# A change to a kernel

A Trainium2 kernel in raw Bass. Each change is traced through the code before it is run; then its result is given, and at the end why.

## The inputs

From the reference program:

~~~python
kernel_name = 'mk_decoder_postln_d4_seqx_r8_d1dc69'
~~~

The reference program's inputs, by name, type and shape:

~~~text
x: float32 [8, 128, 128]
ctx_1024: float32 [8, 128, 128]
mask_Bx1xSxS2_bk1: bool [8, 1, 128, 128]
L0_attn_Wk: float32 [128, 128]
L0_attn_Wv: float32 [128, 128]
L0_attn_Wr: float32 [128, 128]
L0_attn_time_decay: float32 [128]
L0_attn_time_first: float32 [128]
L0_xattn_gamma_media: float32 [128]
L0_xattn_beta_media: float32 [128]
L0_xattn_gamma_lat: float32 [128]
L0_xattn_beta_lat: float32 [128]
L0_xattn_Wq: float32 [128, 1024]
L0_xattn_bq: float32 [1024]
L0_xattn_Wkv: float32 [128, 2048]
L0_xattn_bkv: float32 [2048]
L0_xattn_Wo: float32 [1024, 128]
L0_xattn_bo: float32 [128]
L0_ffn_router_w: float32 [8, 128]
L0_ffn_w13: float32 [8, 128, 512]
L0_ffn_w2: float32 [8, 256, 128]
L1_attn_rot_w: float32 [3, 128]
L1_attn_scale: float32 [1]
L1_attn_bias: float32 []
L1_xattn_Wq: float32 [128, 128]
L1_xattn_bq: float32 [128]
L1_xattn_Wk: float32 [128, 128]
L1_xattn_bk: float32 [128]
L1_xattn_Wv: float32 [128, 128]
L1_xattn_bv: float32 [128]
L1_xattn_Wo: float32 [128, 128]
L1_xattn_bo: float32 [128]
L1_ffn_w_gate: float32 [384, 128]
L1_ffn_w_up: float32 [384, 128]
L1_ffn_w_down: float32 [128, 384]
L2_attn_mix_k: float32 [1, 1, 128]
L2_attn_mix_v: float32 [1, 1, 128]
L2_attn_mix_r: float32 [1, 1, 128]
L2_attn_W_key: float32 [128, 128]
L2_attn_W_value: float32 [128, 128]
L2_attn_W_receptance: float32 [128, 128]
L2_attn_W_output: float32 [128, 128]
L2_attn_time_decay: float32 [16]
L2_attn_time_first: float32 [16]
L2_xattn_wq: float32 [128, 128]
L2_xattn_bq: float32 [128]
L2_xattn_wk: float32 [128, 128]
L2_xattn_bk: float32 [128]
L2_xattn_wv: float32 [128, 128]
L2_xattn_bv: float32 [128]
L2_xattn_wo: float32 [128, 128]
L2_xattn_bo: float32 [128]
L2_ffn_ln1_w: float32 [128]
L2_ffn_ln2_w: float32 [128]
L2_ffn_wq: float32 [128, 128]
L2_ffn_wk: float32 [128, 64]
L2_ffn_wv: float32 [128, 64]
L2_ffn_wo: float32 [128, 128]
L2_ffn_router_w: float32 [128, 8]
L2_ffn_w_gate: float32 [8, 128, 448]
L2_ffn_w_up: float32 [8, 128, 448]
L2_ffn_w_down: float32 [8, 448, 128]
L3_attn_A_log: float32 [64]
L3_attn_WB: float32 [64, 128]
L3_attn_WC: float32 [128, 64]
L3_attn_D: float32 [128]
L3_attn_Wg: float32 [64, 128]
L3_attn_bg: float32 [64]
L3_attn_Wout: float32 [128, 128]
L3_attn_bout: float32 [128]
L3_attn_gamma: float32 [128]
L3_attn_beta: float32 [128]
L3_ffn_router_w: float32 [160, 128]
L3_ffn_expert_bias: float32 [160]
L3_ffn_w_gate: float32 [160, 64, 128]
L3_ffn_w_down: float32 [160, 128, 64]
L3_ffn_w_gate_shared: float32 [64, 128]
L3_ffn_w_down_shared: float32 [128, 64]
~~~

## The kernel

This version passes the check below. Parts that the changes do not touch are left out, as marked.

~~~python
from contextlib import ExitStack
import concourse.bass as bass
from concourse import mybir
F32 = mybir.dt.float32
F32R = mybir.dt.float32r
BF16 = mybir.dt.bfloat16
U8 = mybir.dt.uint8
U32 = mybir.dt.uint32
I32 = mybir.dt.int32
ALU = mybir.AluOpType
ACT = mybir.ActivationFunctionType
AX = mybir.AxisListType
P = 128
B = 8
T = B * P
HALF = T // 2
HB = B // 2
NH, HD = 16, 8
ROWG = 4
GH = NH // ROWG
XH = 8
E = 8
NE, TOPK = 160, 8
GROUPS, CHUNKS = 10, 8
SLOTS = 4
LEAD = 2
EPS = 1e-5
VAR_DOWN = 2.0 ** -64
NB = 2 * T // P + E - 1
ROUND = 1.5 * 2.0 ** 23
QMAX = 32767.0
NEG = -1e15
PACK = [
    ("center", P), ("mean", P), ("ident", P),
    ("l0_wk", P), ("l0_wr", P), ("l0_wv", P), ("l0_td", 1),
    ("x0_wq", XH * P), ("x0_wk", XH * P), ("x0_wv", XH * P), ("x0_wo", XH * P),
    ("x0_bq", XH), ("x0_bv", XH), ("x0_bo", 1), ("x0_gm", 1), ("x0_bm", 1), ("x0_gl", 1), ("x0_bl", 1),
    ("m0_router", E),
    ("l1_rc", 3), ("l1_rs", 3), ("l1_scale", 1), ("l1_bias", 1), ("swap", P),
    ("headmask", GH), ("x1_wq", P), ("x1_wk", P), ("x1_wv", P), ("x1_wo", P),
    ("x1_bq", 1), ("x1_bk", 1), ("x1_bv", 1), ("x1_bo", 1),
    ("f1_gate", 3 * P), ("f1_up", 3 * P), ("f1_down", 3 * P),
    ("l2_mk", 1), ("l2_mv", 1), ("l2_mr", 1), ("l2_td", 1), ("l2_tf", 1),
    ("l2_wk", P), ("l2_wv", P), ("l2_wr", P), ("l2_wo", P), ("l2_gather", 2 * P - NH), ("l2_spread", B * P), ("l2_tdh", 1), ("l2_tfh", 1),
# ... lines 45 to 51 stand in the diff
]
PACK_AT = {}
PACK_COLS = 0
for _name, _cols in PACK:
    PACK_AT[_name] = (PACK_COLS, _cols)
    PACK_COLS += _cols
PIECES = ["x0_wq", "m0_router", "headmask", "l2_mk", "f2_ln1", None]
PIECE_ENDS = [PACK_AT[n][0] if n else PACK_COLS for n in PIECES]
M0_CH, M0_ROWS = 2, 128
M2_HID, M2_CH, M2_ROWS = 448, 4, 112
M2_COLS = 2 * M2_HID + M2_CH * P
# ... lines 63 to 69 stand in the diff
RING = 1408
ARENA = 27792
PARTS = 9600
PARTS_COLS = 4 * RING + 6 * T + 4 * HALF
def program(nc, xT_in, ctxT_in, ctx_in, mask_in, pack_in, sel8_in, count_in, empty_in, caus_in, identb_in,
            m0_up_in, m0_down_in, m2_in, m3_in, out):
    ctx = ExitStack()
    slots_x = nc.dram_tensor("slots_x", (SLOT_ROWS, ROW), F32, kind="Internal").ap()
    slots_y = nc.dram_tensor("slots_y", (2 * T + SLOT_ROWS, P), F32, kind="Internal").ap()
    m3_comb = nc.dram_tensor("m3_comb", (NE, T), F32, kind="Internal").ap()
    with ctx:
        def sb(name, shape, dt=F32):
            return ctx.enter_context(nc.sbuf_tensor(name, shape, dt))
        sems = {}
        def S(name):
            if name not in sems:
                sems[name] = ctx.enter_context(nc.semaphore(name))
            return sems[name]
        ps = ctx.enter_context(nc.psum_tensor("ps", [P, 8, 512], F32))
        pack = sb("pack", [P, PACK_COLS])
        def W(name, lo=0, n=None):
            at, cols = PACK_AT[name]
            return pack[:, at + lo:at + (cols if n is None else lo + n)]
        xT = sb("xT", [P, T])
        ctxT = sb("ctxT", [P, T])
        ctx_tm = sb("ctx_tm", [P, T])
        mask8 = sb("mask8", [P, T], U8)
        maskb = sb("maskb", [P, T], BF16)
        caus = sb("caus", [P, P], BF16)
        identb = sb("identb", [P, P], BF16)
        sel8 = sb("sel8", [P, E * P], BF16)
        upto = sb("upto", [P, 2, P], BF16)
        hsum = sb("hsum", [P, T])
        sq = sb("sq", [P, T])
        rstd = sb("rstd", [P, T])
        small = sb("small", [P, 64])
        eps5 = small[:, 0:1]
        eps6 = small[:, 1:2]
        eps_down = small[:, 54:55]
# ... lines 109 to 113 left out
        with ExitStack() as overlaid:
            overlaid.enter_context(nc.sbuf_tensor("below_parts", [P, PARTS], F32))
            parts = overlaid.enter_context(nc.sbuf_tensor("parts", [P, PARTS_COLS], F32R))
        arena = sb("arena", [P, ARENA])
        def A(lo, *shape):
            n = 1
            for s in shape:
                n *= s
            v = arena[:, lo:lo + n]
            if len(shape) == 2:
                v = v.rearrange("p (a b) -> p a b", a=shape[0])
            elif len(shape) == 3:
                v = v.rearrange("p (a b c) -> p a b c", a=shape[0], b=shape[1])
            elif len(shape) == 4:
                v = v.rearrange("p (a b c d) -> p a b c d", a=shape[0], b=shape[1], c=shape[2])
            return v
# ... lines 130 to 136 left out
            def link(ins):
                count[0] += 1
                ins.then_inc(S(name), 1)
                eng.wait_ge(S(name), count[0])
# ... lines 141 to 243 left out
        m_lg = A(0, B, E)
        m_e = A(64, B, E)
        m_mx = A(128, B)
        m_top = A(192, B, E)
        m_left = A(256, B, E)
        m_w = A(1280, B, E)
        m_s = A(1344, B)
        m_z = A(1352, B)
        m_d = A(1360, B)
        m_parts = A(1408, B * P // 2).bitcast(BF16).rearrange("p (b c) -> p b c", b=B)
        m_wT = A(1920, T // 2).bitcast(BF16)
        m_sg = A(2432, 2, HALF)
        zeros = sb("zeros", [P, HALF], BF16)
        def parts_of(lo, n, cols):
            return parts[:, lo:lo + n * cols].rearrange("p (a b) -> p a b", a=n)
        m_wh, m_wl = parts_of(0, 2, RING), parts_of(2 * RING, 2, RING)
        m_xh, m_xl = parts[:, 4 * RING:4 * RING + T], parts[:, 4 * RING + T:4 * RING + 2 * T]
        m_xwh, m_xwl = parts_of(4 * RING + 2 * T, 2, T), parts_of(4 * RING + 4 * T, 2, T)
        m_hh, m_hl = parts_of(4 * RING + 6 * T, 2, HALF), parts_of(4 * RING + 6 * T + 2 * HALF, 2, HALF)
        m_x2 = A(8576, T)
        s_w = A(9600, E, M2_COLS)
        s_wflat = A(9600, E * M2_COLS)
        s_xs = A(20864, NB, ROW)
        s_to = A(20864, NB * ROW).bitcast(U32).rearrange("p (j c) -> p j c", j=NB)
        s_rows = A(23936, 2, B, ROW)
        s_dest = A(23936, 2 * B * ROW).bitcast(U32).rearrange("p (k b c) -> p k b c", k=2, b=B)
        s_yab = A(23936, 2, B, P)
        s_h = A(3456, 2, M2_HID)
        s_hT = A(4352, 2, HALF)
        s_xT = A(5376, 2, P)
        s_mask = A(5632, (B + 1) * E // 2).bitcast(BF16)
        s_v = A(5696, B, E)
        s_t = A(5760, B, E)
        s_mx = A(5824, B)
        s_sum = A(5832, B)
        s_nb = A(5840, E)
        s_end = A(5848, E)
        s_begin = A(5856, E)
        s_wk = A(5864, 2, B)
# ... lines 283 to 289 stand in the diff
        g_n = small[:, 14:17]
        g_n2 = small[:, 17:20]
        g_a = small[:, 20:21]
        g_b = small[:, 21:22]
        g_rot = A(19584, 3, P)
        g_t = A(19968, 3, P)
        g_q = A(20352, T)
        g_k = A(21376, T)
        g_v = A(22400, B, P)
        g_z = A(23424, B, P)
        g_pt = A(24448, B, P)
        g_av = A(25472, B, P)
        g_sq = A(26496, B, P)
        g_mx = A(27520, B)
        g_sm = A(27528, B)
        g_rc = A(27536, B)
        g_in = A(27544, B)
        q_w = A(25024, 36, 32)
        q_wT = A(26176, 9, P)
        q_ab = A(27328, 36)
        q_sc = A(27364, 36)
        q_inv = A(27400, 36)
        q_part = A(0, 2, 6)
        q_x = A(2432, T)
        q_up = A(3456, 3 * T)
        q_gate = A(6528, 3 * T)
        q_sig = A(9600, 3 * T)
        q_col = small[:, 24:29]
        q_s = small[:, 32:37]
        q_i = small[:, 40:45]
        ones1 = sb("ones1", [1, P])
        ones8 = sb("ones8", [P, GH, 4 * HD])
        q_top = sb("q_top", [1, 8])
        ones8_flat = ones8[:, :, :].rearrange("p a b -> p (a b)")
        r_prev = A(19584, B, P)
        r_ekv = A(19584, T)
        r_diff = A(20608, T)
        r_den = A(20608, P)
        r_k = A(21632, T)
        r_v = A(22656, T)
        r_r = A(23680, T)
        r_sig = r_r
        r_ek = A(24704, T)
        r_sa = A(25728, B, P + 1)
        r_sb = A(26760, P + 1)
        r_dec = small[:, 48:49]
        r_u = small[:, 49:50]
        r_e = small[:, 50:51]
        h_dec, h_u, h_e = small[:, 22:23], small[:, 23:24], small[:, 29:30]
        r_now = sb("r_now", [P, 2, P])
        s_sig = A(0, T)
        s_u = A(1024, T)
        s_st = A(2048, T)
        s_hn = A(4096, T)
        s_a = small[:, 51:52]
        d_r = A(0, T)
        d_s = A(1024, T)
        d_w = small[:, 52:53]
        d_e = small[:, 53:54]
        e_a = A(0, T)
        t_p = A(0, B, NE)
        t_rep = A(1280, B, NE)
        t_top = A(2560, B, TOPK)
        t_s = A(2624, B)
        t_w = A(2688, B, NE)
        t_scaled = A(3968, B, NE)
        t_rows = A(5248, T)
        t_last = A(6272, T)
        t_sg = A(23424, 2, HALF)
        t_sh = A(24448, T)
        t_c = A(0, SLOTS, T)
        def bankb(n):
            return ps[:, n, :].bitcast(BF16)
        CREDIT = {"a_pt": 1, "m_down": 1}
        def credited(eng, *names):
            for name in names:
                eng.sem_inc(S(name), CREDIT.get(name, 1))
        WAVES, UNITS = 2 * B, (E * 2 * M0_CH, NB)
        LEFT = {"a_kproj": 2, "a_qproj": 2, "a_q_ready": 2, "a_k_ready": 2, "a_kb0": GH, "a_kb1": GH, "a_vproj": 1, "a_v_ready": 1,
                "a_scores": WAVES, "a_mx": WAVES, "a_z": WAVES, "a_p": WAVES, "a_turned": WAVES,
# ... lines 370 to 376 stand in the diff
        def R(t, name):
            return S(RUN[t][0] + name)
        def waits(eng, t):
            kind, run = RUN[t]
            def before(name):
                left = LEFT[kind + name]
                return sum(left[0:run]) if isinstance(left, tuple) else run * left
            return lambda name, v: eng.wait_ge(S(kind + name), v + before(name) + CREDIT.get(kind + name, 0))
        def credited_once(eng, t, *names):
            if RUN[t][1] == 0:
                credited(eng, *(RUN[t][0] + name for name in names))
        def narrow_keys_tensor(pe, t):
            piece(pe, t + "_wk")
            pe.wait_ge(S("ctx_loaded"), 16)
            for p in range(2):
                nc.tensor.matmul(bank(6 + p), W(t + "_wk"), half(ctxT, p), start=True, stop=True).then_inc(R(t, "_kproj"), 1)
        def narrow_values_tensor(pe, t, src, first):
            for b in range(B):
                ins = nc.tensor.matmul(ps[:, first + b // HB, (b % HB) * P:(b % HB + 1) * P], src[:, b * P:(b + 1) * P], W(t + "_wv"),
                                       start=True, stop=True, skip_group_check=True)
            ins.then_inc(R(t, "_vproj"), 1)
        def narrow_tensor(pe, t, qsrc, rope, mask, wo, done="y_ready"):
            wait = waits(pe, t)
            mm = nc.tensor.matmul
            if rope:
                for p in range(2):
                    pe.wait_ge(S("f2_h"), p + 1)
                    for first, names, signal in ((4, ("_wk", "_wkr"), "_kproj"), (0, ("_wq", "_wqr"), "_qproj")):
                        for k, name in enumerate(names):
                            ins = mm(bank(first + 2 * k + p), W(t + name), half(qsrc, p), start=True, stop=True)
                        ins.then_inc(R(t, signal), 1)
                wait("_rope_k", 4)
                narrow_values_tensor(pe, t, qsrc, 6)
            else:
                for p in range(2):
                    mm(bank(2 + p), W(t + "_wq"), half(qsrc, p), start=True, stop=True).then_inc(R(t, "_qproj"), 1)
            def scores(b, v):
                for r in range(2 * v, 2 * v + 2):
# ... lines 415 to 417 left out
                for r in range(2 * v, 2 * v + 2):
                    at = slice(32 * r, 32 * r + 32)
                    ins = mm(bank(r), a_q[at, b * P:(b + 1) * P], a_kb[at, :, b * P:(b + 1) * P],
# ... lines 421 to 428 left out
            def weigh(b):
# ... lines 430 to 432 left out
                for n in range(GH):
                    for r in range(ROWG):
                        at = (b * NH + r * GH + n) * 4 * HD - n * HD
                        mm(ps[32 * r:32 * r + 32, 6 + b % 2, 0:P], a_vflat[:, at:at + 4 * HD], a_pt[:, b % 2, r * GH + n, :],
# ... lines 437 to 512 left out
        def narrow_rope_vector(dve, t):
            wait = waits(dve, t)
            for p in range(2):
                for k, (first, proj, part) in enumerate(((4, "_kproj", "_rope_k"), (0, "_qproj", "_rope_q"))):
                    wait(proj, p + 1)
                    for m, tab in enumerate(("cos", "sin")):
# ... lines 519 to 526 left out
        def narrow_vector(dve, t, meanwhile=None):
            wait = waits(dve, t)
            def maxima(v, w):
                wait("_scores", w + 1)
                sc = ps[:, 2 * v:2 * v + 2, :].rearrange("p a (g k) -> p (a g) k", g=4)
                nc.vector.tensor_reduce(a_mx[:, v], sc, AX.X, ALU.max).then_inc(R(t, "_mx"), 1)
# ... lines 533 to 557 left out
        def input_high(act, t, src, ready):
            for p in range(2):
                ready(p)
                nc.scalar.activation(half(m_xh, p), half(src, p), ACT.Copy).then_inc(R(t, "_xh"), 1)
        def input_low(eng, engine, t, src):
            for p in range(2):
                waits(eng, t)("_xh", p + 1)
                engine.tensor_tensor(half(m_xl, p), half(src, p), half(m_xh, p), ALU.subtract).then_inc(R(t, "_xl"), 1)
        def split_weights(pool, t, slot, areas, count):
            for rows, cols in areas:
                ins = nc.gpsimd.tensor_tensor(m_wh[0:rows, slot, cols], ring[0:rows, slot, cols],
# ... lines 569 to 571 left out
            for rows, cols in areas:
                ins = nc.gpsimd.tensor_tensor(m_wl[0:rows, slot, cols], ring[0:rows, slot, cols], m_wh[0:rows, slot, cols], ALU.subtract)
            ins.then_inc(R(t, "_split"), 1)
# ... lines 575 to 594 left out
        def route_vector(dve, t, zterm, link):
# ... lines 596 to 598 left out
            link(V.tensor_reduce(m_mx, lg, AX.X, ALU.max))
# ... lines 600 to 609 left out
            if zterm:
                link(V.tensor_reduce(m_z, m_e, AX.X, ALU.add))
            link(V.scalar_tensor_tensor(out=m_w, in0=m_left, scalar=1.0, in1=m_e, op0=ALU.is_equal, op1=ALU.mult))
            link(V.tensor_reduce(m_s, m_w, AX.X, ALU.add))
# ... lines 614 to 626 left out
            V.tensor_copy(m_wT, bankb(3)).then_inc(R(t, "_wT"), 1)
        def spread_bank(e, p):
            return 6 if isinstance(e, int) and e == 0 and p == 1 else 7
        def mix_tensor(pe, t, CH, ROWS):
# ... lines 631 to 640 left out
            def weights(slot, at, n, rows=P):
                return m_wh[0:rows, slot, at:at + n], m_wl[0:rows, slot, at:at + n]
            def gate(e, slot, u, n):
                c, p = u // 2, u % 2
                if u == 0:
                    wait("_split", e + 1)
                if not isinstance(n, int) or n >= 1:
                    wait("_silu", n)
                mm3(ps[0:ROWS, 2, :], *weights(slot, c * ROWS, ROWS), half(m_xh, p), half(m_xl, p), True, True).then_inc(R(t, "_gate"), 1)
# ... lines 650 to 679 left out
            wait("_wT", 1)
# ... lines 681 to 767 left out
            split(1, 1)
            with pool.Fori(1, E // 2) as i:
                for slot in range(2):
                    waits(pool, t)("_down", UPE * (2 * i + slot - 1))
                    split(2 * i + slot, slot)
        def mix_load(sp, t, up_in, down_in, CH, ROWS):
            def load(e, slot):
                sp.dma_start(ring[:, slot, 0:2 * CH * ROWS], up_in[bass.ds(e, 1), :, :].rearrange("e p n -> p (e n)")).then_inc(R(t, f"_load{slot}"), 16)
                sp.dma_start(ring[0:ROWS, slot, 2 * CH * ROWS:2 * CH * ROWS + CH * P],
                             down_in[bass.ds(e, 1), :, :].rearrange("e p n -> p (e n)")).then_inc(R(t, f"_load{slot}"), 16)
            load(0, 0)
            load(1, 1)
            with sp.Fori(1, E // 2) as i:
                for slot in range(2):
                    waits(sp, t)("_split", 2 * i + slot - 1)
                    load(2 * i + slot, slot)
        def sorted_load(sp):
            sp.dma_start(slots_x, empty_in).then_inc(R("m2", "_load1"), 16)
            sp.wait_ge(S("f2_attn"), 2)
            for e in range(0, E, 2):
                sp.dma_start(s_w[:, e:e + 2, :], m2_in[e:e + 2].rearrange("e p n -> p e n")).then_inc(R("m2", "_load0"), 16)
            sp.wait_ge(S("s_scattered"), 16 * 2 * B)
            for n in range(len(LOADS) - 1):
                lo, hi = LOADS[n], LOADS[n + 1]
                sp.dma_start(s_xs[:, lo:hi, :], slots_x[1 + P * lo:1 + P * hi, :].rearrange("(j s) c -> s j c", s=P)).then_inc(R("m2", f"_c{n}"), 16)
        def sorted_tables(sp):
            sp.wait_ge(S("s_out"), 16 * NB)
            for p in range(2):
                for k in range(2):
                    lo = T * k + HALF * p
                    sp.dma_start(s_yab[:, k, HB * p:HB * (p + 1), :],
                                 slots_y[lo:lo + HALF, :].rearrange("(b t) f -> t b f", t=P)).then_inc(R("slots", ("_z", "_p")[p]), 16)
        def sorted_gpsimd(pool):
            pool.wait_ge(S("f2_attn"), 2)
            nc.gpsimd.iota(s_dest[:, :, :, P], [[T, 2], [P, B]], channel_multiplier=1).then_inc(R("m2", "_split"), 1)
            waits(pool, "m2")("_split", 1)
            waits(pool, "m2")("_load1", 16)
            waits(pool, "m2")("_parts", 4)
            waits(pool, "m2")("_xh", 2)
# ... lines 807 to 813 stand in the diff
                                             s_xs[:, j, 0:P], None).then_inc(S("s_out"), 16)
        def sorted_tensor(pe):
            mm = nc.tensor.matmul
            for b in range(B):
                ins = mm(ps[:, 2, b * E:(b + 1) * E], m_x2[:, b * P:(b + 1) * P], W("m2_router"), start=True, stop=True, skip_group_check=True)
            ins.then_inc(R("m2", "_logits"), 1)
            for p in range(2):
                for b in range(HB * p, HB * (p + 1)):
                    ins = nc.tensor.transpose(ps[:, 4 + p, (b % HB) * P:(b % HB + 1) * P], m_x2[:, b * P:(b + 1) * P], ident)
                ins.then_inc(R("m2", "_xl"), 1)
            fill(14, 6)
            waits(pe, "m2")("_wh", 2)
            mm(ps[:, 3, 0:(B + 1) * E], upto[:, 0, :], s_mask[:, :], start=True, stop=False, skip_group_check=True)
            for k in range(1, B + 1):
# ... lines 828 to 834 stand in the diff
                if j in LOADS:
                    waits(pe, "m2")(f"_c{LOADS.index(j)}", 16)
                nc.tensor.transpose(ps[:, 4, 0:P], s_xs[:, j, 0:P], ident).then_inc(R("m2", "_xwl"), 1)
            def gate_up(j):
                for k, (name, freed) in enumerate((("_gate", "_silu"), ("_up", "_hid"))):
                    if j >= 2:
                        waits(pe, "m2")(freed, j - 1)
                    mm(ps[:, 2 * k + j % 2, 0:M2_HID], s_xT[:, j % 2, :], s_wflat[:, bass.ds(at[j] + k * M2_HID, M2_HID)],
                       start=True, stop=True).then_inc(R("m2", name), 1)
            def turn_h(j):
                waits(pe, "m2")("_hid", j + 1)
                if j >= 2:
                    waits(pe, "m2")("_hl", j - 1)
                for c in range(M2_CH):
                    ins = nc.tensor.transpose(ps[0:M2_ROWS, 5 + j % 2, c * P:(c + 1) * P], s_h[:, j % 2, c * M2_ROWS:(c + 1) * M2_ROWS], ident)
                ins.then_inc(R("m2", "_hh"), 1)
            def down(j):
                waits(pe, "m2")("_hl", j + 1)
                if j >= 1:
                    waits(pe, "m2")("_xwh", j)
                for c in range(M2_CH):
                    ins = mm(ps[:, 7, 0:P], s_hT[0:M2_ROWS, j % 2, c * P:(c + 1) * P],
                             s_wflat[0:M2_ROWS, bass.ds(at[j] + 2 * M2_HID + c * P, P)], start=(c == 0), stop=(c == M2_CH - 1))
                ins.then_inc(R("m2", "_xw"), 1)
            turn_x(0)
            for j in range(NB + 2):
                if j < NB:
                    waits(pe, "m2")("_spread", j + 1)
                    if j + 1 < NB:
                        turn_x(j + 1)
                    gate_up(j)
                if 1 <= j <= NB:
                    turn_h(j - 1)
                if j >= 2:
                    down(j - 2)
            fill(FILL_TABLE, 6)
            waits(pe, "m2")("_pad", 1)
            for p in range(2):
                waits(pe, "slots")(("_z", "_p")[p], 32)
                for b in range(HB * p, HB * (p + 1)):
                    for k in range(2):
                        ins = mm(ps[:, p, (b % HB) * P:(b % HB + 1) * P], s_yab[:, k, b, :], s_diag[k][:, b, :], start=(k == 0), stop=(k == 1),
                                 skip_group_check=True)
                ins.then_inc(S("y_ready"), 1)
        def sorted_scalar(act):
            waits(act, "m2")("_lg", 1)
            nc.scalar.activation(m_e[:, :, :], m_lg[:, :, :], ACT.Exp).then_inc(R("m2", "_e"), 1)
            for p in range(2):
                waits(act, "m2")("_xl", p + 1)
                for k in range(2):
                    nc.scalar.activation(s_rows[:, k, HB * p:HB * (p + 1), 0:P], bank(4 + p).rearrange("p (b c) -> p b c", b=HB),
                                         ACT.Copy).then_inc(R("m2", "_parts"), 1)
            nc.scalar.preload_act_table(ACT.Silu)
            def take_x(j):
                waits(act, "m2")("_xwl", j + 1)
                if j >= 2:
                    waits(act, "m2")("_up", j - 1)
                nc.scalar.activation(s_xT[:, j % 2, :], ps[:, 4, 0:P], ACT.Copy).then_inc(R("m2", "_spread"), 1)
            def silu(j):
                waits(act, "m2")("_gate", j + 1)
                if j >= 2:
                    waits(act, "m2")("_hid", j - 1)
                nc.scalar.activation(m_sg[:, j % 2, 0:M2_HID], ps[:, j % 2, 0:M2_HID], ACT.Silu).then_inc(R("m2", "_silu"), 1)
            def take_y(j):
                waits(act, "m2")("_xw", j + 1)
                nc.scalar.activation(s_xs[:, j, 0:P], ps[:, 7, 0:P], ACT.Copy).then_inc(R("m2", "_xwh"), 1)
            take_x(0)
            for j in range(NB + 2):
                if j + 1 < NB:
                    take_x(j + 1)
                if j < NB:
                    silu(j)
                if j >= 2:
                    take_y(j - 2)
            log_tables()
# ... lines 910 to 915 stand in the diff
            V.tensor_tensor(m_lg, lg, m_mx.unsqueeze(2).to_broadcast([P, B, E]), ALU.subtract).then_inc(R("m2", "_lg"), 1)
            waits(dve, "m2")("_lg", 1)
            for b in range(B):
                ins = V.max(m_top[:, b, :], m_lg[:, b, :])
            link(ins)
            link(V.memset(m_top[:, :, 2:E], 2.0))
            for b in range(B):
                ins = V.match_replace(m_left[:, b, :], m_top[:, b, :], m_lg[:, b, :], 1.0)
            link(ins)
            V.tensor_scalar(s_mask[:, 0:B * E], m_left.rearrange("p b e -> p (b e)"), 1.0, None, ALU.is_equal).then_inc(R("m2", "_wh"), 1)
            waits(dve, "m2")("_e", 1)
            link(V.scalar_tensor_tensor(out=m_w, in0=m_left, scalar=1.0, in1=m_e, op0=ALU.is_equal, op1=ALU.mult))
            link(V.tensor_reduce(m_s, m_w, AX.X, ALU.add))
            link(V.reciprocal(m_d, m_s))
            link(V.tensor_tensor(m_w, m_w, m_d.unsqueeze(2).to_broadcast([P, B, E]), ALU.mult))
            chosen = s_mask[:, 0:B * E].rearrange("p (b e) -> p b e", b=B)
            waits(dve, "m2")("_wh", 2)
            waits(dve, "m2")("_wturned", 1)
            link(V.tensor_scalar(s_nb, ps[:, 3, B * E:(B + 1) * E], P / 2 - 0.5, 1.0 / P, ALU.add, ALU.mult))
            link(V.tensor_scalar(s_nb, s_nb, ROUND, ROUND, ALU.add, ALU.subtract))
            link(V.tensor_tensor_scan(s_end, ones8[:, 0, 0:1].to_broadcast([P, E]), s_nb, 0.0, ALU.mult, ALU.add))
            link(V.tensor_tensor(s_begin, s_end, s_nb, ALU.subtract))
            link(V.scalar_tensor_tensor(out=s_v, in0=s_begin.unsqueeze(1).to_broadcast([P, B, E]), scalar=float(P),
                                        in1=ps[:, 3, 0:B * E].rearrange("p (b e) -> p b e", b=B), op0=ALU.mult, op1=ALU.add))
            link(V.tensor_tensor(s_v, s_v, chosen, ALU.mult))
            link(V.tensor_reduce(s_mx, s_v, AX.X, ALU.max))
            link(V.tensor_reduce(s_sum, s_v, AX.X, ALU.add))
            V.tensor_copy(s_idx[:, 1, :], s_mx).then_inc(R("m2", "_xh"), 1)
            V.tensor_tensor(s_idx[:, 0, :], s_sum, s_mx, ALU.subtract).then_inc(R("m2", "_xh"), 1)
# ... lines 945 to 951 stand in the diff
                link(V.tensor_tensor(taken, taken, m_w, ALU.mult))
                link(V.tensor_reduce(s_wk[:, k, :], taken, AX.X, ALU.add))
            for k in range(2):
                for b in range(B):
                    ins = V.tensor_scalar(s_diag[k][:, b, :], ident, s_wk[:, k, b:b + 1], None, ALU.mult)
            ins.then_inc(R("m2", "_pad"), 1)
            def hidden(j):
                waits(dve, "m2")("_silu", j + 1)
                waits(dve, "m2")("_up", j + 1)
                if j >= 2:
                    waits(dve, "m2")("_hh", j - 1)
                V.tensor_tensor(s_h[:, j % 2, :], m_sg[:, j % 2, 0:M2_HID], ps[:, 2 + j % 2, 0:M2_HID], ALU.mult).then_inc(R("m2", "_hid"), 1)
            def take_h(j):
                waits(dve, "m2")("_hh", j + 1)
                if j >= 2:
                    waits(dve, "m2")("_xw", j - 1)
                V.tensor_copy(s_hT[0:M2_ROWS, j % 2, :], ps[0:M2_ROWS, 5 + j % 2, :]).then_inc(R("m2", "_hl"), 1)
            for j in range(NB + 1):
                if j < NB:
                    hidden(j)
                if j >= 1:
                    take_h(j - 1)
        SCALE8 = HD ** -0.5
        @block.sync
        def _(sp):
            def load_piece(n):
                lo = PIECE_ENDS[n - 1] if n else 0
                sp.dma_start(pack[:, lo:PIECE_ENDS[n]], pack_in[:, lo:PIECE_ENDS[n]]).then_inc(S(f"pack_{n}"), 16)
            sp.dma_start(xT[:, :], xT_in).then_inc(S("x_loaded"), 16)
            load_piece(0)
            sp.dma_start(ctxT[:, :], ctxT_in).then_inc(S("ctx_loaded"), 16)
            load_piece(1)
            sp.dma_start(identb[:, :], identb_in).then_inc(S("consts"), 16)
            sp.dma_start(sel8[:, :], sel8_in).then_inc(S("consts"), 16)
            sp.dma_start(caus[:, :], caus_in).then_inc(S("consts"), 16)
            sp.dma_start(upto[:, :, :].rearrange("p a k -> p (a k)"), count_in).then_inc(S("consts"), 16)
            load_piece(2)
            sp.dma_start(mask8[:, :], mask_in).then_inc(S("mask_loaded"), 16)
            for n in range(3, len(PIECES)):
# ... lines 991 to 993 left out
            waits(sp, "m0")("_split", E)
# ... lines 995 to 997 left out
            def next_load(n, slot):
                waits(sp, "m3")("_split", n - 1)
# ... lines 1000 to 1012 left out
            waits(sp, "m3")("_wT", 2)
# ... lines 1014 to 1035 left out
        def _(pe):
# ... lines 1037 to 1271 left out
            narrow_tensor(pe, "f2", f_h, True, caus, W("f2_wo"), "f2_attn")
# ... lines 1273 to 1323 left out
            def weights(j, at):
                at += (j % 4) * 2 * P
                return m_wh[:, j // 4, at:at + P], m_wl[:, j // 4, at:at + P]
            def gate(i, j, p, n):
                if j % 4 == 0 and p == 0:
                    wait("_split", 2 * i + j // 4 + 1)
                if not isinstance(n, int) or n >= 2:
                    wait("_hid", n - 1)
                mm3(bank(2 + p), *weights(j, 0), half(m_xh, p), half(m_xl, p), True, True).then_inc(R("m3", "_gate"), 1)
# ... lines 1333 to 1361 left out
            wait("_wT", 1)
# ... lines 1363 to 1555 left out
        def _(dve):
# ... lines 1557 to 1565 left out
            def center_rows(w, dst):
                total = wsum[0:w.shape[0], 0:w.shape[1]]
                link(V.tensor_reduce(total, w, AX.X, ALU.add))
# ... lines 1569 to 1606 left out
            def x_maxima(v, w):
                dve.wait_ge(S("x0_scores"), w + 1)
                V.tensor_reduce(x_nm[:, v], ps[:, 2 * v:2 * v + 2, :].rearrange("p a (h k) -> p (a h) k", h=2), AX.X, ALU.max,
# ... lines 1610 to 1664 left out
            for p in range(2):
# ... lines 1666 to 1669 left out
                link(V.tensor_reduce(mx, z, AX.X, ALU.max))
                V.tensor_tensor(z, z, mx.unsqueeze(2).to_broadcast([P, HB, P]), ALU.subtract).then_inc(S("l1_z"), 1)
            for p in range(2):
                dve.wait_ge(S("l1_e"), p + 1)
                link(V.tensor_reduce(g_sm[:, HB * p:HB * (p + 1)], g_z[:, HB * p:HB * (p + 1), :], AX.X, ALU.add))
                link(V.reciprocal(g_rc[:, HB * p:HB * (p + 1)], g_sm[:, HB * p:HB * (p + 1)]))
            for p in range(2):
# ... lines 1677 to 1682 left out
                link(V.tensor_reduce(g_in[:, HB * p:HB * (p + 1)], s2, AX.X, ALU.add))
# ... lines 1684 to 1695 left out
            def four_bits(b):
                at = PACK_AT["f1_gate"][0]
                wts = pack[:, at:at + 9 * P].rearrange("p (a k) -> p a k", k=32)
                if b == 0:
                    link(V.tensor_reduce(q_ab, wts, AX.X, ALU.max, apply_absolute_value=True))
# ... lines 1701 to 1721 left out
            def over_partitions(n):
                dve.wait_ge(S("f1_colT"), n + 1)
                V.tensor_reduce(q_top[:, n:n + 1], ps[0:1, 2 if n else 0, 0:P], AX.X, ALU.max).then_inc(S("f1_top"), 1)
# ... lines 1725 to 1729 left out
            def largest(n, src):
                return V.tensor_reduce(q_col[:, n:n + 1], src, AX.X, ALU.max, apply_absolute_value=True)
# ... lines 1732 to 1739 left out
            for k, buf in enumerate((q_up, q_gate)):
                for n in range(6):
                    dve.wait_ge(S("f1_up_gate"), 6 * k + n + 1)
                    ins = V.tensor_reduce(q_part[:, k, n:n + 1], buf[:, n * HALF:(n + 1) * HALF], AX.X, ALU.max, apply_absolute_value=True)
# ... lines 1744 to 1853 left out
            link(V.tensor_reduce(t_s, t_top, AX.X, ALU.add))
# ... lines 1855 to 1866 left out
            V.tensor_copy(half(t_rows, 1), bank(5)).then_inc(R("m3", "_wT"), 1)
            V.tensor_copy(half(t_last, 1)[0:NE - P, :], ps[0:NE - P, 7, :]).then_inc(R("m3", "_wT"), 1)
# ... lines 1869 to 1891 left out
            waits(dve, "m3")("_wT", 2)
# ... lines 1893 to 1958 left out
def _pack(i):
    import numpy as np
    f = np.float32
    def rows(w):
        out = np.zeros((P, w.shape[1]), f)
        out[0:w.shape[0]] = w
        return out
    def col(v):
        return rows(v.reshape(-1, 1))
    def doubled(w):
        return np.repeat(w.reshape(P, 8, HD), 2, axis=1).reshape(P, P)
    def swapped(w):
        return w.reshape(P, NH, 2, HD // 2)[:, :, ::-1, :].reshape(P, P)
    by_head = lambda w: w.reshape(P, XH, P)
    turned = lambda w: by_head(w).transpose(2, 1, 0).reshape(P, XH * P)
    n = np.arange(P)
    swap = np.zeros((P, P), f)
    swap[n[0::2], n[1::2]] = 1
    swap[n[1::2], n[0::2]] = -1
    inv_freq = (1.0 / np.power(f(10000.0), np.arange(0, HD, 2, dtype=f) / f(HD), dtype=f)).astype(f)
    ang = np.arange(P, dtype=f)[:, None] * inv_freq[None, :]
    cos = np.tile(np.concatenate([np.cos(ang), np.cos(ang)], 1).T, (NH, 1))
    sin = np.tile(np.concatenate([-np.sin(ang), np.sin(ang)], 1).T, (NH, 1))
    kv = i["L0_xattn_Wkv"]
    rot = i["L1_attn_rot_w"].reshape(3, P // 2, 2)
    natural = lambda w: w.reshape(3, P, P).transpose(1, 0, 2).reshape(P, 3 * P)
    wk2, wv2 = doubled(i["L2_ffn_wk"]), doubled(i["L2_ffn_wv"])
    parts = {
        "center": np.eye(P, dtype=f) - f(1 / P), "mean": np.full((P, P), 1 / P, f), "ident": np.eye(P, dtype=f),
        "l0_wk": i["L0_attn_Wk"].T, "l0_wr": i["L0_attn_Wr"].T, "l0_wv": i["L0_attn_Wv"].T, "l0_td": col(i["L0_attn_time_decay"]),
        "x0_wq": turned(i["L0_xattn_Wq"]), "x0_wk": turned(kv[:, :XH * P]), "x0_wv": turned(kv[:, XH * P:]),
        "x0_wo": i["L0_xattn_Wo"].reshape(XH, P, P).transpose(1, 0, 2).reshape(P, XH * P),
        "x0_bq": i["L0_xattn_bq"].reshape(XH, P).T, "x0_bv": i["L0_xattn_bkv"][XH * P:].reshape(XH, P).T,
        "x0_bo": col(i["L0_xattn_bo"]), "x0_gm": col(i["L0_xattn_gamma_media"]), "x0_bm": col(i["L0_xattn_beta_media"]),
        "x0_gl": col(i["L0_xattn_gamma_lat"]), "x0_bl": col(i["L0_xattn_beta_lat"]),
        "m0_router": i["L0_ffn_router_w"].T,
        "l1_rc": np.repeat(rot[:, :, 0], 2, axis=1).T, "l1_rs": np.repeat(rot[:, :, 1], 2, axis=1).T,
        "l1_scale": np.broadcast_to(i["L1_attn_scale"].reshape(1, 1), (P, 1)),
        "l1_bias": np.broadcast_to(i["L1_attn_bias"].reshape(1, 1), (P, 1)), "swap": swap,
        "headmask": (n[:, None] // HD % GH == n[None, 0:GH]).astype(f),
        "x1_wq": i["L1_xattn_Wq"], "x1_wk": i["L1_xattn_Wk"], "x1_wv": i["L1_xattn_Wv"], "x1_wo": i["L1_xattn_Wo"],
        "x1_bq": col(i["L1_xattn_bq"]), "x1_bk": col(i["L1_xattn_bk"]), "x1_bv": col(i["L1_xattn_bv"]), "x1_bo": col(i["L1_xattn_bo"]),
        "f1_gate": natural(i["L1_ffn_w_gate"]), "f1_up": natural(i["L1_ffn_w_up"]), "f1_down": i["L1_ffn_w_down"],
        "l2_mk": col(i["L2_attn_mix_k"]), "l2_mv": col(i["L2_attn_mix_v"]), "l2_mr": col(i["L2_attn_mix_r"]),
        "l2_td": col(np.repeat(i["L2_attn_time_decay"], HD)), "l2_tf": col(np.repeat(i["L2_attn_time_first"], HD)),
        "l2_wk": i["L2_attn_W_key"].T, "l2_wv": i["L2_attn_W_value"].T, "l2_wr": i["L2_attn_W_receptance"].T, "l2_wo": i["L2_attn_W_output"].T,
        "l2_gather": (P - NH + n[:, None] // HD == np.arange(2 * P - NH)[None, :]).astype(f),
        "l2_spread": (n[:, None] == np.arange(B * P)[None, :] // HD).astype(f),
        "l2_tdh": col(np.tile(i["L2_attn_time_decay"], B)), "l2_tfh": col(np.tile(i["L2_attn_time_first"], B)),
        "x2_wq": i["L2_xattn_wq"].T, "x2_wk": i["L2_xattn_wk"].T, "x2_wv": i["L2_xattn_wv"].T, "x2_wo": i["L2_xattn_wo"].T,
        "x2_bq": col(i["L2_xattn_bq"]), "x2_bk": col(i["L2_xattn_bk"]), "x2_bv": col(i["L2_xattn_bv"]), "x2_bo": col(i["L2_xattn_bo"]),
# ... lines 2010 to 2016 stand in the diff
        "m3_router": i["L3_ffn_router_w"].T, "m3_sgate": i["L3_ffn_w_gate_shared"].T, "m3_sdown": rows(i["L3_ffn_w_down_shared"].T),
        "m3_lead": (n[:, None] == np.arange(LEAD * P)[None, :] // (P // 2)).astype(f),
        "m3_bias": np.broadcast_to(i["L3_ffn_expert_bias"].reshape(1, NE), (P, NE)),
    }
    return np.concatenate([np.asarray(parts[name], f).reshape(P, cols) for name, cols in PACK], axis=1)
def kernel(**inputs):
    import ml_dtypes
    import numpy as np
    import concourse.bacc as bacc
    from concourse.bass_utils import run_bass_kernel_spmd
    i = {k: np.asarray(v) for k, v in inputs.items()}
    bf = ml_dtypes.bfloat16
    feature_major = lambda a: np.ascontiguousarray(a.transpose(2, 0, 1).reshape(P, T))
    token_major = lambda a: np.ascontiguousarray(a.transpose(1, 0, 2).reshape(P, T))
    sel8 = np.zeros((P, E, P), np.float32)
    for e in range(E):
        sel8[3 * e:3 * e + 3, e, :] = 1
    pairs = np.arange(NE // 2).reshape(GROUPS, CHUNKS)
    gate = i["L3_ffn_w_gate"].reshape(NE // 2, P, P).transpose(0, 2, 1)
    down = i["L3_ffn_w_down"].transpose(0, 2, 1).reshape(NE // 2, P, P)
    m3 = np.stack([gate[pairs], down[pairs]], axis=2).reshape(2 * GROUPS, 4, 2, P, P)
    m3 = m3.transpose(0, 3, 1, 2, 4).reshape(2 * GROUPS, P, 1024)
    down2 = i["L2_ffn_w_down"].reshape(E, M2_CH, M2_ROWS, P).transpose(0, 2, 1, 3).reshape(E, M2_ROWS, M2_CH * P)
    down2 = np.concatenate([down2, np.zeros((E, P - M2_ROWS, M2_CH * P), np.float32)], axis=1)
    m2 = np.concatenate([i["L2_ffn_w_gate"], i["L2_ffn_w_up"], down2], axis=2)
    upto = np.stack([np.triu(np.ones((P, P))), np.ones((P, P))], axis=1)
    empty = np.zeros((SLOT_ROWS, ROW), np.float32)
    empty[:, P] = (2 * T + np.arange(SLOT_ROWS)).astype(np.int32).view(np.float32)
    w13, w2 = i["L0_ffn_w13"], i["L0_ffn_w2"]
    chunked = lambda w, ch, rows: w.reshape(E, ch, rows, P).transpose(0, 2, 1, 3).reshape(E, rows, ch * P)
    arrays = {
        "xT_in": feature_major(i["x"]), "ctxT_in": feature_major(i["ctx_1024"]), "ctx_in": token_major(i["ctx_1024"]),
        "mask_in": i["mask_Bx1xSxS2_bk1"].reshape(B, P, P).transpose(1, 0, 2).reshape(P, T),
        "pack_in": _pack(i),
        "sel8_in": sel8.reshape(P, E * P).astype(bf), "count_in": upto.reshape(P, 2 * P).astype(bf), "empty_in": empty,
        "caus_in": np.where(np.tril(np.ones((P, P), bool)), 0.0, -1e30).astype(bf), "identb_in": np.eye(P).astype(bf),
        "m0_up_in": w13, "m0_down_in": chunked(w2, M0_CH, M0_ROWS),
        "m2_in": m2,
        "m3_in": m3,
# ... lines 2056 to 2058 left out
    for name, a in arrays.items():
        arrays[name] = a = np.ascontiguousarray(a)
        args.append(nc.dram_tensor(name, a.shape, mybir.dt.from_np(a.dtype), kind="ExternalInput").ap())
# ... lines 2062 to 2064 left out
    return np.ascontiguousarray(r.results[0]["out"].reshape(P, B, P).transpose(1, 2, 0))
~~~

## The check

Each version is built for the chip and then run in the instruction-level simulator with its race detector on. The run must end, and the outputs must be finite and agree with the reference within bounds. A version can fail by a data race, a semaphore race, a deadlock, NaN or inf, wrong values, a read of memory that it has not written, or a refusal by the build. The simulator fills memory that was never written with NaN and refuses most reads of bytes that still belong to an earlier tile.

## Change 1, to the kernel above

~~~diff
--- before.py
+++ after.py
@@ -45,7 +45,7 @@
     ("x2_wq", P), ("x2_wk", P), ("x2_wv", P), ("x2_wo", P),
     ("x2_bq", 1), ("x2_bk", 1), ("x2_bv", 1), ("x2_bo", 1),
     ("f2_ln1", 1), ("f2_ln2", 1), ("f2_wq", P), ("f2_wqr", P), ("f2_wk", P), ("f2_wkr", P),
-    ("f2_wv", P), ("f2_wo", P), ("m2_router", E), ("m2_block", NB), ("cos", P), ("sin", P),
+    ("f2_wv", P), ("f2_wo", P), ("m2_router", E), ("m2_block", NB), ("m2_octal", NB), ("cos", P), ("sin", P),
     ("l3_alog", 1), ("l3_bg", 1), ("l3_d", 1), ("l3_bout", 1), ("l3_gamma", 1), ("l3_beta", 1),
     ("l3_wb", 64), ("l3_wg", 64), ("l3_wc", P), ("l3_wout", P),
     ("m3_router", NE), ("m3_sgate", 64), ("m3_sdown", P), ("m3_bias", NE), ("m3_lead", LEAD * P),
@@ -63,7 +63,8 @@
 ROW = P + 1
 SLOT_ROWS = 16 * (NB * P // 16 + 1)
 LOADS = (0, 1, 4, 12, NB)
-FILL_SCATTER, FILL_TABLE = 70, 30
+NEARLY = (1, 5)
+FILL_SCATTER, FILL_TABLE = 17, 28
 LAYERS = 12
 FOLDED = (0, 1, 4, 5, 6, 7, 9, 10)
 SUMMED = (2, 3, 8, 11)
@@ -283,7 +284,8 @@
         s_idx = A(5880, 2 * B).bitcast(U32).rearrange("p (k b) -> p k b", k=2)
         s_cmp = A(5896, NB, E)
         s_cnt = A(6080, NB)
-        s_off = A(6104, NB).bitcast(I32)
+        s_packed = A(6104, 24)
+        s_off = A(6128, 3).bitcast(I32)
         s_diag = (A(6528, B, P), A(8576, B, P))
         g_c = small[:, 8:11]
         g_s = small[:, 11:14]
@@ -370,7 +372,7 @@
                 "a_pt": WAVES, "a_weighed": B, "a_rec": B, "a_oT": B, "a_rope_k": 0, "a_rope_q": 0,
                 "m_logits": 1, "m_lg": 1, "m_e": 1, "m_pad": 1, "m_parts": (3, 4), "m_wturned": 1, "m_wT": 1, "m_spread": (2 * E, NB), "m_xw": (2 * E, NB),
                 "m_xwh": (2 * E, NB), "m_xwl": (2 * E, NB),
-                "m_xh": 2, "m_xl": 2, "m_wh": (2 * E, 2), "m_split": (E, 1),
+                "m_xh": 2, "m_xl": 2, "m_wh": (2 * E, 2), "m_split": (E, 2),
                 "m_gate": UNITS, "m_silu": UNITS, "m_up": UNITS, "m_hid": UNITS, "m_hh": UNITS, "m_hl": UNITS, "m_down": (UNITS[0] - 2, 0),
                 "m_load0": (16 * E, 64), "m_load1": (16 * E, 16), **{f"m_c{slot}": (0, 16) for slot in range(SLOTS)}}
         RUN = {"x1": ("a", 0), "x2": ("a", 1), "f2": ("a", 2), "slots": ("a", 3), "m0": ("m", 0), "m2": ("m", 1), "m3": ("m", 2)}
@@ -807,7 +809,8 @@
             for k in range(2):
                 for b in range(B):
                     nc.gpsimd.indirect_dma_start(slots_x, bass.IndirectOffsetOnAxis(ap=s_idx[:, k, b:b + 1], axis=0),
-                                                 s_rows[:, k, b, :], None).then_inc(S("s_scattered"), 16)
+                                                 s_rows[:, k, b, :], None,
+                                                 engine_sem=R("m2", "_split") if (k, b) == NEARLY else None).then_inc(S("s_scattered"), 16)
             for j in range(NB):
                 waits(pool, "m2")("_xwh", j + 1)
                 nc.gpsimd.indirect_dma_start(slots_y, bass.IndirectOffsetOnAxis(ap=s_to[:, j, P:P + 1], axis=0),
@@ -828,7 +831,9 @@
                 ins = mm(ps[:, 3, k * E:(B + 1) * E], upto[:, 1, :], s_mask[:, 0:(B + 1 - k) * E], start=False, stop=(k == B), skip_group_check=True)
             ins.then_inc(R("m2", "_wturned"), 1)
             waits(pe, "m2")("_wT", 1)
-            at = [pe.value_load(s_off[0:1, j:j + 1], min_val=0, max_val=(E - 1) * M2_COLS) for j in range(NB)]
+            octals = [pe.value_load(s_off[0:1, n:n + 1], min_val=0, max_val=2 ** 24 - 1) for n in range(3)]
+            at = [octals[j // 8] // 8 ** (j % 8) % 8 * M2_COLS for j in range(NB)]
+            waits(pe, "m2")("_split", 2)
             fill(FILL_SCATTER, 6)
             waits(pe, "m2")("_load0", 16 * E // 2)
             def turn_x(j):
@@ -910,6 +915,7 @@
         def sorted_vector(dve, link):
             V = nc.vector
             V.memset(s_mask[:, B * E:(B + 1) * E], 0.0).then_inc(R("m2", "_wh"), 1)
+            link(V.memset(s_packed[0:1], 0.0))
             waits(dve, "m2")("_logits", 1)
             lg = ps[:, 2, 0:B * E].rearrange("p (b e) -> p b e", b=B)
             link(V.tensor_reduce(m_mx, lg, AX.X, ALU.max))
@@ -945,7 +951,9 @@
             link(V.tensor_tensor(s_cmp[0:1], s_end[0:1].unsqueeze(1).to_broadcast([1, NB, E]),
                                  W("m2_block")[0:1, :].unsqueeze(2).to_broadcast([1, NB, E]), ALU.is_le))
             link(V.tensor_reduce(s_cnt[0:1], s_cmp[0:1], AX.X, ALU.add))
-            V.tensor_scalar(s_off[0:1], s_cnt[0:1], E - 1.0, float(M2_COLS), ALU.min, ALU.mult).then_inc(R("m2", "_wT"), 1)
+            link(V.scalar_tensor_tensor(out=s_packed[0:1, 0:NB], in0=s_cnt[0:1], scalar=E - 1.0, in1=W("m2_octal")[0:1, :], op0=ALU.min, op1=ALU.mult))
+            link(V.tensor_reduce(s_cnt[0:1, 0:3], s_packed[0:1].rearrange("p (n k) -> p n k", n=3), AX.X, ALU.add))
+            V.tensor_copy(s_off[0:1], s_cnt[0:1, 0:3]).then_inc(R("m2", "_wT"), 1)
             link(V.tensor_tensor(s_t, s_v, s_mx.unsqueeze(2).to_broadcast([P, B, E]), ALU.is_equal))
             link(V.tensor_tensor(s_v, chosen, s_t, ALU.subtract))
             for k, taken in ((1, s_t), (0, s_v)):
@@ -2010,7 +2018,8 @@
         "f2_ln1": col(i["L2_ffn_ln1_w"]), "f2_ln2": col(i["L2_ffn_ln2_w"]),
         "f2_wq": i["L2_ffn_wq"], "f2_wqr": swapped(i["L2_ffn_wq"]),
         "f2_wk": wk2, "f2_wkr": swapped(wk2), "f2_wv": wv2, "f2_wo": i["L2_ffn_wo"],
-        "m2_router": i["L2_ffn_router_w"], "m2_block": np.broadcast_to(np.arange(NB, dtype=f).reshape(1, NB), (P, NB)), "cos": cos, "sin": sin,
+        "m2_router": i["L2_ffn_router_w"], "m2_block": np.broadcast_to(np.arange(NB, dtype=f).reshape(1, NB), (P, NB)),
+        "m2_octal": np.broadcast_to((f(8) ** (np.arange(NB) % 8)).astype(f).reshape(1, NB), (P, NB)), "cos": cos, "sin": sin,
         "l3_alog": col(i["L3_attn_A_log"]), "l3_bg": col(i["L3_attn_bg"]), "l3_d": col(i["L3_attn_D"]), "l3_bout": col(i["L3_attn_bout"]),
         "l3_gamma": col(i["L3_attn_gamma"]), "l3_beta": col(i["L3_attn_beta"]),
         "l3_wb": i["L3_attn_WB"].T, "l3_wg": i["L3_attn_Wg"].T, "l3_wc": rows(i["L3_attn_WC"].T), "l3_wout": i["L3_attn_Wout"].T,
~~~

### Trace

1. The diff, hunk by hunk.
 - PACK gains `("m2_octal", NB)` after `m2_block`: 23 columns, 92 bytes per partition.
 - `NEARLY = (1, 5)` is new; the two fill counts become 17 and 28.
 - `s_packed` takes arena columns 6104 to 6127; `s_off` moves to 6128 to 6130, three int32 words.
 - `LEFT["m_split"]` goes from `(E, 1)` to `(E, 2)`.
 - The scatter with (k, b) = (1, 5) gets `engine_sem=R("m2", "_split")`.
 - TensorE loads three registers, derives 23 offsets from them, and waits for `_split` 2.
 - VectorE clears `s_packed[0:1]` early, then packs, reduces and converts.
 - `_pack` supplies `m2_octal`.

2. Pack layout. NB = 2*1024/128 + 8 - 1 = 23. Could the insertion shift a column that someone finds by a fixed number? `PACK_AT` is rebuilt from the list and `W` goes through it. `_pack` concatenates by `for name, cols in PACK`, with `reshape(P, cols)`; `m2_octal` is broadcast to (128, 23), which fits. The piece boundaries are names: `m2_octal` lies after `f2_ln1`, so it is in the last piece, the same one as `m2_block`. An earlier VectorE instruction in `sorted_vector` reads `W("m2_block")[0:1, :]`, so a wait that covers that read covers the new one, since one DMA and one semaphore bring the whole piece. The growth is 92 bytes, and the full total cannot be formed because lines 109 to 113 are left out.

3. Arena ranges. `s_cmp` is 5896 to 6079, `s_cnt` 6080 to 6102, `s_packed` 6104 to 6127, `s_off` 6128 to 6130, and `s_diag[0]` starts at 6528. `s_xT` ends at 5631. No printed m2 buffer overlaps the new words. The old `s_off` already took 6104 to 6126.

4. The early clear: `link(V.memset(s_packed[0:1], 0.0))` runs before `waits(dve, "m2")("_logits", 1)`. Could it hit words that attention f2 is still reading? It follows `V.memset(s_mask[:, B * E:(B + 1) * E], 0.0)`, which writes columns 5664 to 5667 of the same arena at that point. The definitions of the `a_` buffers and the lines that call `sorted_vector` are left out, so the owner of column 6104 before m2 does not show. The logits read `m_x2`, made from the finished attention, but the printed lines do not show which engine makes it. Nothing printed conflicts; a small residue stays open.

5. The packing on VectorE. The memset covers all 24 words on partition 0. `scalar_tensor_tensor` writes words 0 to 22 as min(cnt, 7) * 8^(j % 8). The reduce views 24 words as 3 by 8, so word 23 is the cleared zero: no unwritten word is read. Both arithmetic instructions are inside `link`, which increments and waits, so the same-engine read-after-write that the Trainium skill's VectorE page calls unsafe is ordered here. The reduce overwrites `s_cnt[0:1, 0:3]`; its former reader, the product, has completed through its `link`. `tensor_copy` reads `s_cnt` after another `link`. No later printed instruction writes `s_cnt`, `s_packed` or `s_off`.

6. Precision. Are the packed numbers exact? With every digit 7 the sum is 8^8 - 1 = 16777215 = 2^24 - 1. Each partial sum is an integer below 2^24, and the Trainium skill's VectorE page puts integer exactness below 2^24 in fp32. The copy to int32 therefore gives the exact number. The third group has seven digits and a zero.
 All operands start on partition 0: no quadrant mismatch between the two SBUF inputs. The reduce output is fp32.

7. The decode: `octals[j // 8] // 8 ** (j % 8) % 8 * M2_COLS`. Power binds first, then left to right: ((octal // 8^k) % 8) * 1408.
 - j = 0: octals[0] // 1 % 8, the lowest digit.
 - j = 11: octals[1] // 512 % 8, digit 3, which was packed with 8^(11 % 8) = 512.
 - j = 22: octals[2] // 262144 % 8, digit 6.
 Each matches the former min(cnt, 7) * 1408. The largest offset is 9856. The gate/up slice with k = 1 ends at 9856 + 896 = 10752, and the last down slice at 9856 + 896 + 384 + 128 = 11264 = E * M2_COLS, exactly the end. `max_val=2 ** 24 - 1` admits the greatest value. Expressions on loaded values are lowered to register operations; the old code already added constants to them. Division and remainder are new in print, and their divisors are powers of two and positive. Only three loaded values have to be kept where there were 23, though derived ones need temporaries.

8. Does TensorE read `s_off` after it is written? `waits(pe, "m2")("_wT", 1)` precedes the loads, and `_wT` is now incremented by the `tensor_copy` that writes `s_off`. The increment moved with the last writer; the count in m2 remains 1, as `"m_wT": 1` says.

9. `_split` counts. m0 leaves 8. In m2 `iota` brings 9, and Pool's own `waits(pool, "m2")("_split", 1)` is 1 + 8 = 9. The marked scatter is to add one: 10. TensorE waits 2 + 8 = 10. For m3 the base becomes 8 + 2 = 10, through `sum(left[0:run])`, matching. Could an m3 increment satisfy TensorE's wait early? m3's splits come later on Pool, after the scatters in queue order, and would find the count at 10 already. Both m2 increments come from Pool, the second issued only after Pool waited for the first; no mixed-source ambiguity. If the engine increment were 16 rather than 1, m3 waits would pass early; but the separate `then_inc(S("s_scattered"), 16)` counts the data, and the name `engine_sem` with the table's 2 points to an engine increment of 1.

10. Is there a cycle? Pool reaches scatter (1, 5), the 14th of 16, after `_load1` 16, `_parts` 4 and `_xh` 2. `_xh` comes from VectorE after `_wturned`, which TensorE issues before its new wait. `_parts` needs `_xl` from TensorE's transposes, earlier too. `_load1` is on the sync queue with no dependency on the new wait. VectorE reaches `_wT` without anything TensorE does later. No cycle. The new wait orders no data: the transposed rows still need `_c{n}` behind `s_scattered` 256.

11. Fills. `fill(…, 6)` targets bank 6 at the same places; only its count changes. `turn_h` uses banks 5 and 6 later on the same TensorE queue, and TensorE writes land in issue order by the Trainium skill's PSUM page. Its body is left out; no printed semaphore counts fills.

12. Weighing. The riskiest new access is the memset of columns 6104 to 6127 before the logits wait; the adjoining `s_mask` clear at 5664 does not prove that those columns are free, and the deciding lines are left out. The other risk is whether `engine_sem` and register division lower as read. The data dependency into TensorE closes with `.then_inc(R("m2", "_wT"), 1)` on the final copy; values, bounds and counts agree. The forecast is a pass.

Verdict before the run: it passes the check (chance of passing: 83 in 100).

### Result

The version passed the check. It also gave the right result on a Trainium2 chip.

## Why change 1 passed

A near version failed with a semaphore race:

~~~text
SemaphoreRace: PE (I-3112) waits for semaphore $115 s_scattered >= 208, which can be met by Pool (I-8602) (incremented it to 16), Pool (I-8605) (incremented it to 32), Pool (I-8608) (incremented it to 48), Pool (I-8611) (incremented it to 64), Pool (I-8614) (incremented it to 80), Pool (I-8617) (incremented it to 96), Pool (I-8620) (incremented it to 112), Pool (I-8623) (incremented it to 128), Pool (I-8626) (incremented it to 144), Pool (I-8629) (incremented it to 160), Pool (I-8632) (incremented it to 176), Pool (I-8635) (incremented it to 192), Pool (I-8638) (incremented it to 208) and also by Pool (I-8611) (incremented it to 64), Pool (I-8614) (incremented it to 80), Pool (I-8617) (incre [cut]
~~~

From that version to this one:

~~~diff
--- before.py
+++ after.py
@@ -64,4 +64,5 @@
 SLOT_ROWS = 16 * (NB * P // 16 + 1)
 LOADS = (0, 1, 4, 12, NB)
+NEARLY = (1, 5)
 FILL_SCATTER, FILL_TABLE = 17, 28
 LAYERS = 12
@@ -372,5 +373,5 @@
                 "m_logits": 1, "m_lg": 1, "m_e": 1, "m_pad": 1, "m_parts": (3, 4), "m_wturned": 1, "m_wT": 1, "m_spread": (2 * E, NB), "m_xw": (2 * E, NB),
                 "m_xwh": (2 * E, NB), "m_xwl": (2 * E, NB),
-                "m_xh": 2, "m_xl": 2, "m_wh": (2 * E, 2), "m_split": (E, 1),
+                "m_xh": 2, "m_xl": 2, "m_wh": (2 * E, 2), "m_split": (E, 2),
                 "m_gate": UNITS, "m_silu": UNITS, "m_up": UNITS, "m_hid": UNITS, "m_hh": UNITS, "m_hl": UNITS, "m_down": (UNITS[0] - 2, 0),
                 "m_load0": (16 * E, 64), "m_load1": (16 * E, 16), **{f"m_c{slot}": (0, 16) for slot in range(SLOTS)}}
@@ -809,5 +810,6 @@
                 for b in range(B):
                     nc.gpsimd.indirect_dma_start(slots_x, bass.IndirectOffsetOnAxis(ap=s_idx[:, k, b:b + 1], axis=0),
-                                                 s_rows[:, k, b, :], None).then_inc(S("s_scattered"), 16)
+                                                 s_rows[:, k, b, :], None,
+                                                 engine_sem=R("m2", "_split") if (k, b) == NEARLY else None).then_inc(S("s_scattered"), 16)
             for j in range(NB):
                 waits(pool, "m2")("_xwh", j + 1)
@@ -832,5 +834,5 @@
             octals = [pe.value_load(s_off[0:1, n:n + 1], min_val=0, max_val=2 ** 24 - 1) for n in range(3)]
             at = [octals[j // 8] // 8 ** (j % 8) % 8 * M2_COLS for j in range(NB)]
-            pe.wait_ge(S("s_scattered"), 16 * 13)
+            waits(pe, "m2")("_split", 2)
             fill(FILL_SCATTER, 6)
             waits(pe, "m2")("_load0", 16 * E // 2)
~~~

The easiest place to break was TensorE's wait partway through sixteen scatters. In the near version `pe.wait_ge(S("s_scattered"), 16 * 13)` asks for 208 while Pool issues all sixteen without waiting between them, each adding 16. The message says that 208 can be met by the thirteen increments from I-8602 to I-8638, and also by a set that begins at I-8611, the fourth; that list is cut, but the fourth to the sixteenth are likely, also thirteen. The rule behind the message: an increment that the wait does not count, but that can help reach the same count in place of one it counts, must be ordered after the wait or after the increments that it counts; the last three scatters are ordered after neither. The Trainium skill's DMA page agrees that DMAs in flight on one semaphore can fill each other's count.

Here the scatter at `NEARLY = (1, 5)` carries `engine_sem=R("m2", "_split")`, and TensorE waits for `_split` 2, plus 8 from m0: 10. Before it only `iota` adds one in m2, and Pool waits for that, so one set of increments reaches 10. `"m_split": (E, 2)` shifts the m3 counts to match. The remaining wait on `s_scattered`, 16 * 2 * B = 256, needs every scatter.

The TensorE wait only times `fill`; the rows read are guarded by `_c{n}` behind 256. The near version's harm on a chip was not run.

The trace in hindsight. The forecast was right. Step 9 decided it: base 8, `iota` to 9, the marked scatter to 10, all from Pool and in order. Step 10 correctly saw that the wait orders no data. One sentence of step 5 is too wide: `t_rows = A(5248, T)` spans columns 5248 to 6271, so m3's printed `V.tensor_copy(half(t_rows, 1), bank(5))` later writes the arena columns of `s_cnt`, `s_packed` and `s_off`; it belongs to m3, the run after m2, so the forecast does not change. Step 9 took `engine_sem` as an increment of 1 from its name and the table; the passing run settles that in the simulator. Steps 4 and 12 left the owner of column 6104 open because lines are left out; the pass shows no race there in the simulator, and the chip's right result shows no wrong value in that run. Steps 7 and 12 left open how the register division lowers; both results agree with the decode. The trace did not say why a `s_scattered` wait at 208 would be refused.

To carry over. When an engine must wait for a midpoint in a run of DMAs that share a semaphore and are not waited for one by one, check whether other completions can reach the same count; waiting for the full total, or on a separate semaphore with a single way to its value, avoids that.
